# A change to a kernel

A Trainium2 kernel in raw Bass. Each change is traced through the code before it is run; then its result is given, and at the end why.

## The kernel

This version passes the check below. Parts that the changes do not touch are left out, as marked.

~~~python
import math
from contextlib import ExitStack
import numpy as np
import concourse.bass as bass
from concourse import mybir
F32 = mybir.dt.float32
F16 = mybir.dt.float16
U8 = mybir.dt.uint8
U32 = mybir.dt.uint32
ALU = mybir.AluOpType
ACT = mybir.ActivationFunctionType
AX = mybir.AxisListType.X
P = 128
B, L, D = 128, 64, 128
H = 16
DH = D // H
HH = H // 2
E, HID, G = 8, 256, 32
N = B * L
NT = N // P
U = 4
NS = NT // U
# ... lines 23 to 27 left out
VB = 32
J = H // 2
KTOP = 2
PAIRS = [(a, b) for a in range(E) for b in range(a + 1, E)]
NP = len(PAIRS)
# ... lines 33 to 39 stand in the diff
RW = 2 * D + E + 1
ROUND = float(1 << 23)
CH = 9
# ... lines 43 to 53 stand in the diff
    half = D // 2
    periods = np.float32(1.0) / np.float32(10000.0) ** (np.arange(half, dtype=np.float32) / np.float32(half))
    angles = np.arange(L, dtype=np.float32)[:, None] * periods[None, :].astype(np.float32)
    return np.stack([np.sin(angles), np.cos(angles)], axis=-1).reshape(L, D).astype(np.float32)
def build(nc, x, ctxT, mask, wqT, bq, wkT, bk, wvT, bv, woT, bo, wg1, bg1, wg2, w_in, w_out, out):
    pe_c = nc.inline_tensor(np.ascontiguousarray(position_encodings().T), name="pe_t")
    ident_c = nc.inline_tensor(np.eye(P, dtype=np.float32), name="ident")
# ... lines 61 to 70 left out
    ones_c = nc.inline_tensor(ones_cols, name="value_ones")
    tri_c = nc.inline_tensor((np.arange(P)[:, None] < np.arange(P)[None, :]).astype(np.float16), name="before")
# ... lines 73 to 84 stand in the diff
    fields = {k: np.broadcast_to(np.asarray(v, np.float32), (P, np.shape(v)[-1])) for k, v in fields.items()}
    ends = np.cumsum([v.shape[1] for v in fields.values()])
# ... lines 87 to 93 stand in the diff
    pad_c = nc.inline_tensor(padding, name="padding_rows")
    rows_d = nc.dram_tensor("routed_rows", [ROWS, RW], F32, kind="Internal").ap()
    x_r = x.rearrange("(t p) d -> p t d", p=P)
    with ExitStack() as ctx:
        def sb(name, shape, dt=F32):
            return ctx.enter_context(nc.sbuf_tensor(name, shape, dt))
        def sem(name):
            return ctx.enter_context(nc.semaphore(name))
        bank = [ctx.enter_context(nc.psum_tensor(f"bank{i}", [P, 512], F32)) for i in range(4)]
        W0, W1, XB, YB = bank
        S2, PT2 = (ctx.enter_context(nc.psum_tensor(n, [P, 1024], F32)) for n in ("scores", "probs_t"))
        SA, SB, PTA, PTB = S2[:, 0:512], S2[:, 512:1024], PT2[:, 0:512], PT2[:, 512:1024]
# ... lines 106 to 110 left out
        bvb_s, cvec = sb("bvb_s", [P, P]), sb("cvec", [P, D])
        pe_s, ident = sb("pe_s", [P, L]), sb("ident_s", [P, P])
        causal = sb("causal_s", [P, L])
        ones_s = sb("ones_s", [P, 2 * VB])
# ... lines 115 to 123 stand in the diff
        negmask = sb("negmask", [P, 2, 2 * U, L], F16)
        spread_s = sb("spread_s", [P, P], F16)
        stat1, mv1, rstd1 = sb("stat1", [P, U, 6]), sb("mv1", [P, U, 2]), sb("rstd1", [P, U])
        xn = sb("xn", [P, U, D])
# ... lines 128 to 142 left out
        rows = sb("rows", [P, RR, U, RW])
# ... lines 144 to 160 left out
        s_scat = [sem(f"rows_scattered{i}") for i in range(RR)]
        s_w = sem("weights_in")
        s_x, s_cx, s_m = ([sem(f"{n}{i}") for i in range(RING)] for n in ("x_loaded", "ctx_loaded", "mask_loaded"))
# ... lines 164 to 171 left out
        s_kx = [sem(f"keys_spread{i}") for i in range(2)]
        KXD = 16 * 2 * HH
        s_wg2z = sem("wg2_zeroed")
        s_w2, s_w3 = sem("attention_constants_in"), sem("routing_constants_in")
# ... lines 176 to 187 stand in the diff
        xb = sb("xb", [P, RX, RW])
        xbT = sb("xbT", [P, RH, BLK])
        hb = sb("hb", [P, RH, 4, BLK])
        gtmp, gate = sb("gtmp", [P, 2, E]), sb("gate", [P, RH, 2])
# ... lines 192 to 219 stand in the diff
            @block.sync
            def _(sp):
# ... lines 222 to 228 stand in the diff
                def spread_keys(par):
                    for h in range(H):
                        rows_of_head = slice(h * DH, (h + 1) * DH)
                        sp.dma_start(kx[rows_of_head, par, h % HH, :], kT[rows_of_head, par, :]
# ... lines 233 to 264 left out
                def body(s, i, par):
                    for u in range(U):
# ... lines 267 to 270 left out
                        if u == 3 and s < NS - 2:
                            sp.wait_ge(s_kev, s + 3)
                            sp.wait_ge(s_sc, 4 * s + 4)
# ... lines 274 to 298 stand in the diff
            @block.tensor
            def _(pe):
                def t_x(s):
                    pe.wait_ge(s_xn, s + 1)
                    for u in range(U):
                        last = nc.tensor.transpose(W0[:, u * P:(u + 1) * P], xn[:, u, :], ident[:, :])
                    last.then_inc(s_xt, 1)
# ... lines 306 to 363 left out
                def project_o(t):
                    if t:
                        pe.wait_ge(s_res, t)
                    pe.wait_ge(s_norm, t + 1)
                    nc.tensor.matmul(YB[:, 0:P], onT[:, t % 2, :], wo_s[:, :], start=True, stop=True).then_inc(s_y, 1)
# ... lines 369 to 384 left out
                def transpose_rows(r):
                    pe.wait_ge(s_xn2, r + 1)
                    for u in range(U):
                        last = nc.tensor.transpose(W1[:, u * P:(u + 1) * P], rows[:, r % RR, u, 0:D], ident[:, :])
                    last.then_inc(s_rt, 1)
                def gate_hidden(r):
                    pe.wait_ge(s_rte, r + 1)
                    for u in range(U):
                        last = nc.tensor.matmul(W1[u * G:(u + 1) * G, 0:P], wg1_s[:, :], xt2[:, u * P:(u + 1) * P],
                                                start=True, stop=True)
                    last.then_inc(s_rg, 1)
                def gate_logits(r):
                    pe.wait_ge(s_rge, r + 1)
                    nc.tensor.matmul(YB[:, 256:256 + U * E], hid_s[:, :], wg2_s[:, :, :].rearrange("p u e -> p (u e)"),
                                     start=True, stop=True).then_inc(s_rl, 1)
                def rank_tokens(r):
                    pe.wait_ge(s_sel, r + 1)
                    o, n = 288, 288 + U * NP
                    nc.tensor.matmul(YB[:, o:n], tri_s[:, :], sel16[:, :, :].rearrange("p u e -> p (u e)"),
                                     start=True, stop=False, skip_group_check=True)
                    for k in range(1, U):
                        nc.tensor.matmul(YB[:, o + k * NP:n], ones16[:, :],
                                         sel16[:, 0:U - k, :].rearrange("p u e -> p (u e)"),
                                         start=False, stop=False, skip_group_check=True)
                    for u in range(U):
# ... lines 410 to 415 stand in the diff
                        before = u or runs(s, 1)
# ... lines 417 to 432 left out
                        if u == 0 and runs(s, 2):
                            if runs(s, 0, NS - 2):
                                pe.wait_ge(s_kev, s + 2)
# ... lines 436 to 441 stand in the diff
                        if before:
                            if u > 1 or runs(s, 1):
                                pe.wait_ge(s_res, t - 1)
                            if u == 2 and runs(s, 2):
                                pe.wait_ge(s_lsh, s - 1)
                            if u == 0 and runs(s, 3):
                                pe.wait_ge(s_pch, CNT * (s - 3) + 2)
                            if u == 1 and runs(s, 2):
                                gate_logits(s - 2)
                            if u == 3 and runs(s, 2):
                                rank_tokens(s - 2)
                            project_o(t - 1)
                        if u == 0 and runs(s, 2):
# ... lines 455 to 481 stand in the diff
                        skip_runtime_bounds_check_because="made on the chip, zero and one for blocks that hold no rows")
                    return values
                def transposes(b):
                    pe.wait_ge(s_xb[b % RX], 16 * (b // RX + 1))
                    if b > 1:
                        pe.wait_ge(s_bte, b - 1)
                    nc.tensor.transpose(TBK[b % 2][:, 0:BLK], xb[:, b % RX, 0:D], ident[:, :]).then_inc(s_bt, 1)
                def up(b):
# ... lines 490 to 493 left out
                    for j in range(2):
                        for c in range(2):
                            last = nc.tensor.matmul(UBK[b % 2][:, (2 * j + c) * BLK:(2 * j + c + 1) * BLK],
# ... lines 497 to 499 left out
                def down(b, experts):
# ... lines 501 to 503 left out
                    for j in range(2):
                        for c in range(2):
                            last = nc.tensor.matmul(DBK[b % 2][:, j * D:(j + 1) * D], hb[:, b % RH, 2 * j + c, :],
                                                    wo[:, bass.ds(experts[j], 1), c, :].rearrange("p e d -> p (e d)"),
# ... lines 508 to 517 stand in the diff
                    for b in range(first, first + n):
                        if b + 1 < NB:
                            up(b + 1)
# ... lines 521 to 526 stand in the diff
                    act.wait_ge(s_k, s + 1)
                    nc.scalar.activation(kT[:, par, :], W1[:, :], ACT.Identity, bias=bk_s[:, :]).then_inc(s_kev, 1)
# ... lines 529 to 532 left out
                def v_evac(s):
# ... lines 534 to 537 left out
                    for b in range(2):
                        for p in range(2):
                            o = b * VB + p * DH
                            last = nc.scalar.activation(vx[p * 64:p * 64 + 64, s % 2, :, :, o:o + DH],
# ... lines 542 to 552 left out
                    act.dma_start(dst, src).then_inc(s_w2, 16)
# ... lines 554 to 560 stand in the diff
                    act.wait_ge(s_r2, r + 1)
                    for u in range(U):
                        last = nc.scalar.activation(rows[:, r % RR, u, 0:D], rows[:, r % RR, u, X1:X1 + D], ACT.Identity,
                                                    bias=shift2[:, u:u + 1], scale=rstd2[:, u:u + 1])
                    last = nc.scalar.activation(rows[:, r % RR, :, TOK], token_rows[:, r * U:(r + 1) * U], ACT.Copy)
                    last.then_inc(s_xn2, 1)
# ... lines 567 to 578 left out
                def xt2_evac(r):
                    act.wait_ge(s_rt, r + 1)
                    nc.scalar.activation(xt2[:, :], W1[:, :], ACT.Copy).then_inc(s_rte, 1)
                def gate_gelu(r):
                    act.wait_ge(s_rg, r + 1)
                    if runs(r, 1):
                        act.wait_ge(s_rl, r)
                    nc.scalar.activation(hid_s[:, :], W1[:, 0:P], ACT.Gelu, bias=bg1_s[:, :]).then_inc(s_rge, 1)
                def gate_exp(r):
                    act.wait_ge(s_lsh, r + 1)
                    nc.scalar.activation(ex[:, :, :], lg[:, :, :], ACT.Exp).then_inc(s_rex, 1)
                def body(s, i, par):
                    for u in range(U):
# ... lines 592 to 613 left out
                        if u == 3 and runs(s, 1):
                            ln2_norm(s - 1)
                for s in range(NS):
# ... lines 617 to 629 stand in the diff
                        act.wait_ge(s_dn, b - RH + 1)
# ... lines 631 to 637 stand in the diff
                        skip_runtime_bounds_check_because="made on the chip, zero and one for blocks that hold no rows")
                    return values
                def copy_w_in(b, experts):
                    if b >= RH:
                        act.wait_ge(s_up, b - RH + 1)
                    for j in range(2):
                        nc.scalar.copy(wi[:, b % RH, j, :],
# ... lines 645 to 656 stand in the diff
            @block.vector
            def _(dve):
# ... lines 659 to 665 stand in the diff
                        last = nc.vector.bn_aggr(mv1[:, u, :], stat1[:, u, :])
                    last.then_inc(s_stat, 1)
# ... lines 668 to 686 left out
                def normalise(t):
                    if t > 1:
                        dve.wait_ge(s_y, t - 1)
                    dve.wait_ge(s_pv, t + 1)
                    nc.vector.reciprocal(rden[:, :], XB[:, P:2 * P]).then_inc(s_rden, 1)
                    dve.wait_ge(s_rden, t + 1)
                    nc.vector.tensor_tensor(onT[:, t % 2, :], XB[:, 0:P], rden[:, :], ALU.mult).then_inc(s_norm, 1)
                def residual(t):
                    dve.wait_ge(s_y, t + 1)
                    dve.wait_ge(s_xres, t // U + 1)
# ... lines 697 to 703 stand in the diff
                    for u in range(U):
                        last = nc.vector.bn_stats(stat2[:, u, :], rows[:, r % RR, u, X1:X1 + D])
                    last.then_inc(s_st2, 1)
                def ln2_variance():
                    for u in range(U):
                        last = nc.vector.bn_aggr(mv2[:, u, :], stat2[:, u, :])
                    last.then_inc(s_mv2, 1)
# ... lines 711 to 721 left out
                    def link(n, ins):
                        ins.then_inc(s_ch, 1)
                        dve.wait_ge(s_ch, r * CH + n)
# ... lines 725 to 752 left out
                def count_tokens(r):
                    dve.wait_ge(s_rank, r + 1)
                    run = run_s[:, :]
                    nc.vector.tensor_tensor(rank[:, :, :], YB[:, 288:288 + U * NP].rearrange("p (u e) -> p u e", e=NP),
                                            run.unsqueeze(1).broadcast_to([P, U, NP]), ALU.add
                                            ).then_inc(s_pch, 1)
                    dve.wait_ge(s_pch, CNT * r + 1)
                    nc.vector.tensor_tensor(run, YB[:, 288 + U * NP:288 + (U + 1) * NP], run, ALU.add
                                            ).then_inc(s_pch, 1)
                def positions(r):
                    dve.wait_ge(s_pch, CNT * r + 2)
                    nc.vector.tensor_tensor(rank[:, :, :], rank[:, :, :], sel16[:, :, :], ALU.mult).then_inc(s_pch, 1)
                    dve.wait_ge(s_pch, CNT * r + 3)
# ... lines 766 to 816 stand in the diff
                nc.vector.memset(two_largest[:, :, :], -2.0).then_inc(s_two, 1)
                nc.vector.memset(cum[:, :, :], 0.0).then_inc(s_cum, 1)
# ... lines 819 to 822 left out
                nc.vector.tensor_scalar(bq_scaled[:, :], bq_s[:, :], SCALE, None, ALU.mult).then_inc(s_bqs, 1)
# ... lines 824 to 838 left out
                def body(s, i, par):
                    for u in range(U):
# ... lines 841 to 849 left out
                        if u == 0 and runs(s, 3):
                            dve.wait_ge(s_y, t - 1)
                            count_tokens(s - 3)
                        if u == 2 and runs(s, 2):
                            dve.wait_ge(s_y, t - 1)
# ... lines 855 to 860 stand in the diff
                            ln1_variance()
# ... lines 862 to 885 left out
                        if u == 3 and runs(s, 2):
# ... lines 887 to 914 stand in the diff
                        dve.wait_ge(s_up, b - RH + 1)
# ... lines 916 to 921 stand in the diff
                        dve.wait_ge(s_yb, b - RH + 1)
                    if b >= RY:
                        dve.wait_ge(s_ysc[b % RY], 16 * (b // RY))
                    nc.vector.tensor_tensor(gtmp[:, :, :],
                                            xb[:, b % RX, GATE:GATE + E].unsqueeze(1).broadcast_to([P, 2, E]),
                                            expert_oh[:, b, :, :], ALU.mult).then_inc(s_gm, 1)
                    nc.vector.tensor_copy(token_row[:, b % RY:b % RY + 1], xb[:, b % RX, TOK:TOK + 1]).then_inc(s_tok, 1)
                    dve.wait_ge(s_gm, b + 1)
                    nc.vector.reduce_sum(gate[:, b % RH, :], gtmp[:, :, :], AX).then_inc(s_gt, 1)
                def gated(b):
# ... lines 932 to 937 left out
                    nc.vector.scalar_tensor_tensor(out=yb[:, b % RY, :], in0=DBK[b % 2][:, D:2 * D],
                                                   scalar=gate[:, b % RH, 1:2], in1=part[:, b % 2, :],
                                                   op0=ALU.mult, op1=ALU.add).then_inc(s_yb, 1)
                xbT_evac(0)
                xbT_evac(1)
                for b in range(NB):
                    pick_gates(b)
# ... lines 945 to 950 stand in the diff
                    pool.wait_ge(s_cx[s % RING], 16 * (s // RING + 1))
                    if s:
                        pool.wait_ge(s_k, s)
                    nc.gpsimd.tensor_tensor(ctx_k[:, :].rearrange("p (b k) -> p b k", k=L),
                                            ctx_in[:, s % RING, :].rearrange("p (b k) -> p b k", k=L), pe_s[:, :].unsqueeze(1).broadcast_to([P, 2 * U, L]),
                                            ALU.add).then_inc(s_cp, 1)
                def rstd_1(s):
# ... lines 958 to 960 left out
                    nc.gpsimd.tensor_tensor(var1[:, :], mv1[:, :, 1], eps_s[:, :], ALU.add).then_inc(s_va1, 1)
                    nc.gpsimd.tensor_tensor(shift1[:, :], mv1[:, :, 0], minus_one[:, :], ALU.mult).then_inc(s_va1, 1)
                    pool.wait_ge(s_va1, 3 * s + 2)
                    nc.gpsimd.tensor_tensor(rstd1[:, :], var1[:, :], minus_half[:, :], ALU.pow).then_inc(s_va1, 1)
                    pool.wait_ge(s_va1, 3 * s + 3)
# ... lines 966 to 972 stand in the diff
                nc.gpsimd.memset(eps_s[:, :], EPS).then_inc(s_mh, 1)
# ... lines 974 to 996 left out
                def rows_complete(r):
                    pool.wait_ge(s_gate, r + 1)
                    pool.wait_ge(s_xn2, r + 1)
                    pool.wait_ge(s_pos, r + 1)
                def scatter_rows(r, tiles):
                    for u in tiles:
                        nc.gpsimd.indirect_dma_start(
                            out=rows_d, out_offset=bass.IndirectOffsetOnAxis(ap=pos[:, r % RR, u:u + 1], axis=0),
                            in_=rows[:, r % RR, u, :], in_offset=None).then_inc(s_scat[r % RR], 16)
                def body(s, i, par):
                    for u in range(U):
                        if u == 0:
                            if runs(s, 3):
                                rows_complete(s - 3)
                                scatter_rows(s - 3, (0,))
                        if u == 1:
# ... lines 1013 to 1019 stand in the diff
                                residual_bias(s + 1)
# ... lines 1021 to 1034 stand in the diff
                def scatter_out(b):
                    pool.wait_ge(s_tok, b + 1)
                    pool.wait_ge(s_yb, b + 1)
                    nc.gpsimd.indirect_dma_start(
                        out=out, out_offset=bass.IndirectOffsetOnAxis(ap=token_row[:, b % RY:b % RY + 1], axis=0),
                        in_=yb[:, b % RY, :], in_offset=None, bounds_check=N - 1, oob_is_err=False
                        ).then_inc(s_ysc[b % RY], 16)
                rows_complete(NS - 3)
# ... lines 1043 to 1052 stand in the diff
    import concourse.bacc as bacc
    from concourse.bass_utils import run_bass_kernel_spmd
# ... lines 1055 to 1071 left out
    ins = [nc.dram_tensor(n, a.shape, mybir.dt.from_np(a.dtype), kind="ExternalInput").ap() for n, a in arrays.items()]
# ... lines 1073 to 1076 left out
~~~

## The check

Each version is built for the chip and then run in the instruction-level simulator with its race detector on. The run must end, and the outputs must be finite and agree with the reference within bounds. A version can fail by a data race, a semaphore race, a deadlock, NaN or inf, wrong values, a read of memory that it has not written, or a refusal by the build. The simulator fills memory that was never written with NaN and refuses most reads of bytes that still belong to an earlier tile.

## Change 1, to the kernel above

~~~diff
--- before.py
+++ after.py
@@ -33,7 +33,11 @@
 BLK = P
 REG = N + BLK
 NB = (N + NP * (BLK - 1)) // BLK
-assert NB <= P
+EARLY = 13
+NA = 24
+assert NB <= P and NA * BLK <= EARLY * U * P - NP * (BLK - 1)
+PART_OF = (0, NA)
+NBS = (NA, NB - NA)
 IDLE_AT = NP * REG
 ROWS = IDLE_AT + BLK
 X1, GATE, TOK = D, 2 * D, 2 * D + E
@@ -43,11 +47,14 @@
 CNT = 4
 RING = 5
 RR = 4
+RR_X = 6
 GB = 4
-GROUPS = [(b, min(GB, NB - b)) for b in range(0, NB, GB)]
-RX = 8
+GROUPS = [(p, b, min(GB, PART_OF[p] + NBS[p] - b)) for p in range(2) for b in range(PART_OF[p], PART_OF[p] + NBS[p], GB)]
+PADS_BEFORE = (4, 5)
+RX = 10
 RH = 3
-RY = 6
+RY = 10
+SCATTER_AT = (4, 12)
 SHIFTS = (1, 2, 4, 8, 16)
 LEAD = SHIFTS[-1]
 def position_encodings():
@@ -73,12 +80,12 @@
     first_of, second_of = (np.array([q[i] for q in PAIRS], np.float32) for i in range(2))
     tile_no, row_no = np.arange(NT)[None, :], np.arange(P)[:, None]
     fields = {
-        "region": np.arange(NP) * REG,
         "experts": np.arange(E),
         "bits": 2 ** np.arange(E),
         "codes": 2 ** first_of + 2 ** second_of,
         "to_next": np.concatenate([np.diff(first_of, append=0.0), np.diff(second_of, append=1.0)]),
         "base": np.stack([BLK * np.arange(P), np.zeros(P), np.ones(P)], axis=1),
+        "first": np.arange(NP + 1) * REG,
         "row": row_no,
         "token": tile_no * P + row_no,
     }
@@ -87,7 +94,7 @@
     place = {k: slice(int(e) - v.shape[1], int(e)) for (k, v), e in zip(fields.items(), ends)}
     NR = int(ends[-1])
     routing_c = nc.inline_tensor(np.ascontiguousarray(np.concatenate(list(fields.values()), axis=1)), name="routing")
-    region_c = nc.inline_tensor(np.ascontiguousarray(fields["region"]), name="region_starts")
+    region_c = nc.inline_tensor(np.ascontiguousarray(fields["first"][:, 0:NP]), name="region_starts")
     next_c = nc.inline_tensor(np.ascontiguousarray(fields["to_next"]), name="expert_steps")
     padding = np.zeros((BLK, RW), np.float32)
     padding[:, TOK] = N + np.arange(BLK)
@@ -115,9 +122,9 @@
         wg1_s, bg1_s, wg2_s = sb("wg1_s", [D, G]), sb("bg1_s", [P, 1]), sb("wg2_s", [P, U, E])
         tri_s, ones16 = sb("tri_s", [P, P], F16), sb("ones16", [P, P], F16)
         run_s, routing = sb("run_s", [P, NP]), sb("routing_s", [P, NR])
-        region_s, experts_s, bits, codes, base, row_no, token_rows = (
-            routing[:, place[k]] for k in ("region", "experts", "bits", "codes", "base", "row", "token"))
-        x_all = sb("x_all", [P, NT, D])
+        experts_s, bits, codes, base, row_no, token_rows, first_row = (
+            routing[:, place[k]] for k in ("experts", "bits", "codes", "base", "row", "token", "first"))
+        x_in = sb("x_in", [P, RR_X, U, D])
         ctx_in = sb("ctx_in", [P, RING, U * P])
         mask_in = sb("mask_in", [P, RING, 2 * U, L], U8)
         ctx_k = sb("ctx_k", [P, U * P])
@@ -176,12 +183,13 @@
         NW, NW2, NW3 = 6, 7, 5 + 2 * U
         count, blocks_f = sb("count", [P, NP]), sb("blocks_f", [P, 2, NP])
         cum = sb("cum", [P, 2, LEAD + NP])
+        apart, taken, used = sb("apart", [P, NP]), sb("taken", [P, NP + 1]), sb("used", [P, NP])
         tails = sb("tails", [P, NP], U32)
         past = sb("past", [P, NP])
         to_next, moved = sb("to_next", [P, 3, NP]), sb("moved", [P, 3, NP])
         of_block = sb("of_block", [P, 3])
         spread_out = sb("spread_out", [P, 3, P])
-        row_table, expert_table = sb("row_table", [P, P], U32), sb("expert_table", [P, P, 2], U32)
+        row_table, expert_table = sb("row_table", [P, NB], U32), sb("expert_table", [P, NB, 2], U32)
         expert_oh = sb("expert_oh", [P, NB, 2, E])
         wi_all, wo = sb("wi_all", [P, E, HID]), sb("wo", [P, E, 2, D])
         wi = sb("wi", [P, RH, 2, HID])
@@ -192,28 +200,17 @@
         part = sb("part", [P, 2, D])
         yb = sb("yb", [P, RY, D])
         token_row = sb("token_row", [P, RY], U32)
-        s_tab, s_spread, s_tabp, s_tabd, s_wo, s_cum, s_tails, s_pad = (sem(n) for n in (
-            "table_chain", "table_spread", "table_in_psum", "tables_ready", "expert_weights_in", "cum_zeroed",
+        s_tab, s_of, s_used, s_spread, s_tabp, s_tabd, s_wo, s_cum, s_tails, s_pad = (sem(n) for n in (
+            "table_chain", "bins_found", "first_part_taken", "table_spread", "table_in_psum", "tables_ready", "expert_weights_in", "cum_zeroed",
             "tails_ready", "padding_stored"))
         s_xb = [sem(f"rows_loaded{i}") for i in range(RX)]
         s_wi = sem("w_in_copied")
         s_ysc = [sem(f"out_rows_scattered{i}") for i in range(RY)]
         s_tok, s_part = (sem(n) for n in ("token_rows_ready", "first_expert_added"))
-        PAD_SP, PAD_ACT = range(0, NP // 2), range(NP // 2, NP)
-        def pad_regions(engine, queue, bins):
-            for first in range(bins.start, bins.stop, NP // 4):
-                _, values = nc.values_load_multi_w_load_instructions(
-                    tails[0:1, first:first + NP // 4], engines=[engine], min_val=0, max_val=ROWS - BLK,
-                    skip_runtime_bounds_check_because="made on the chip by counting into existing regions")
-                for k in range(NP // 4):
-                    start = (first + k) * REG
-                    at = nc.s_assert_within(values[k], start, start + N,
-                                            skip_runtime_bounds_check_because="a region holds all tokens")
-                    queue.dma_start(rows_d[bass.ds(at, BLK), :], pad_c.ap()).then_inc(s_pad, 16)
         (s_bt, s_bte, s_up, s_gl, s_dn, s_gm, s_gt, s_yb) = (sem(n) for n in (
             "block_transposed", "xbT_ready", "up_in_psum", "gelu_ready", "down_in_psum", "gate_masked", "gate_picked",
             "yb_ready"))
-        TBK, UBK, DBK = [SA, SB], [PTA, PTB], [XB, W0]
+        TBK, UBK, DBK, TABLE = [SA, SB], [PTA, PTB], [XB, W0], [W0, W1]
         def runs(s, lo=0, hi=NS - 1):
             return not isinstance(s, int) or lo <= s <= hi
         with nc.Block() as block:
@@ -222,7 +219,9 @@
                 def load_ctx(s):
                     sp.dma_start(ctx_in[:, s % RING, :], ctxT[:, s * (U * P):(s + 1) * (U * P)]).then_inc(s_cx[s % RING], 16)
                 def load_x(s):
-                    sp.dma_start(x_all[:, s * U:(s + 1) * U, :], x_r[:, s * U:(s + 1) * U, :]).then_inc(s_x[s % RING], 16)
+                    if s >= RR_X:
+                        sp.wait_ge(s_res, U * (s - RR_X + 1))
+                    sp.dma_start(x_in[:, s % RR_X, :, :], x_r[:, s * U:(s + 1) * U, :]).then_inc(s_x[s % RING], 16)
                 def load_mask(s):
                     sp.dma_start(mask_in[:, s % RING, :, :], mask[s * 2 * U:(s + 1) * 2 * U, :].partition_broadcast(P)
                                  ).then_inc(s_m[s % RING], 16)
@@ -274,25 +273,41 @@
                             spread_keys(par)
                 for s in range(NS):
                     body(s, s // 2, s % 2)
+                def pad_regions(bins):
+                    for first in range(bins.start, bins.stop, NP // 4):
+                        _, values = nc.values_load_multi_w_load_instructions(
+                            tails[0:1, first:first + NP // 4], engines=[mybir.EngineType.SP], min_val=0, max_val=ROWS - BLK,
+                            skip_runtime_bounds_check_because="made on the chip by counting into existing regions")
+                        for k in range(NP // 4):
+                            start = (first + k) * REG
+                            at = nc.s_assert_within(values[k], start, start + N,
+                                                    skip_runtime_bounds_check_because="a region holds all tokens")
+                            sp.dma_start(rows_d[bass.ds(at, BLK), :].rearrange("(a r) w -> a (r w)", a=16),
+                                         pad_c.ap().rearrange("(a r) w -> a (r w)", a=16)).then_inc(s_pad, 16)
                 def load_group(g):
-                    first, n = GROUPS[g]
+                    p, first, n = GROUPS[g]
+                    if first == PART_OF[p]:
+                        sp.wait_ge(s_tabd, 3 * p + 1)
                     _, values = nc.values_load_multi_w_load_instructions(
                         row_table[0:1, first:first + n], engines=[mybir.EngineType.SP], min_val=0, max_val=ROWS - BLK,
                         skip_runtime_bounds_check_because="made on the chip from block numbers of existing regions")
-                    if g == 0:
-                        sp.wait_ge(s_pad, 16 * (NP + 1))
+                    if first == PART_OF[p]:
+                        if p:
+                            sp.wait_ge(s_pad, 16 * (NP + 1))
                         for i in range(RR):
-                            sp.wait_ge(s_scat[i], 16 * U * (NS // RR))
+                            sp.wait_ge(s_scat[i], 16 * U * len(range(i, NS if p else EARLY, RR)))
                     for k in range(n):
                         b = first + k
                         if b >= RX:
                             sp.wait_ge(s_bt, b - RX + 1)
                             sp.wait_ge(s_yb, b - RX + 1)
                         sp.dma_start(xb[:, b % RX, :], rows_d[bass.ds(values[k], BLK), :]).then_inc(s_xb[b % RX], 16)
-                sp.wait_ge(s_tails, 1)
-                pad_regions(mybir.EngineType.SP, sp, PAD_SP)
-                sp.wait_ge(s_tabd, 1)
                 for g in range(len(GROUPS)):
+                    if g in PADS_BEFORE:
+                        if g == PADS_BEFORE[0]:
+                            sp.wait_ge(s_tails, 1)
+                        half = PADS_BEFORE.index(g)
+                        pad_regions(range(half * NP // 2, (half + 1) * NP // 2))
                     load_group(g)
                 for i in range(RY):
                     sp.wait_ge(s_ysc[i], 16 * len(range(i, NB, RY)))
@@ -410,6 +425,11 @@
                         last = nc.tensor.matmul(YB[:, n:n + NP], ones16[:, :], sel16[:, u, :],
                                                 start=False, stop=(u == U - 1), skip_group_check=True)
                     last.then_inc(s_rank, 1)
+                def turn_table(p):
+                    pe.wait_ge(s_spread, p + 1)
+                    for k in range(3):
+                        last = nc.tensor.transpose(TABLE[p][:, k * P:(k + 1) * P], spread_out[:, k, :], ident[:, :])
+                    last.then_inc(s_tabp, 1)
                 def body(s, i, par):
                     for u in range(U):
                         t = s * U + u
@@ -436,6 +456,8 @@
                             transpose_rows(s - 2)
                         if u == 3 and runs(s, 0, NS - 2):
                             project_v(s + 1)
+                        if u == 2 and s == NS - 1:
+                            turn_table(0)
                         if u == 0:
                             pe.wait_ge(s_vev, s + 1)
                         values(t, u)
@@ -455,27 +477,33 @@
                             gate_hidden(s - 2)
                 for s in range(NS):
                     body(s, s // 2, s % 2)
+                pe.wait_ge(s_pch, CNT * (NS - 3) + 2)
+                project_o(NT - 1)
                 transpose_rows(NS - 2)
                 gate_hidden(NS - 2)
-                pe.wait_ge(s_pch, CNT * (NS - 3) + 2)
-                project_o(NT - 1)
-                pe.wait_ge(s_res, NT)
-                gate_logits(NS - 2)
-                pe.wait_ge(s_rge, NS - 1)
-                transpose_rows(NS - 1)
-                pe.wait_ge(s_lsh, NS - 1)
-                rank_tokens(NS - 2)
-                gate_hidden(NS - 1)
-                pe.wait_ge(s_pch, CNT * (NS - 2) + 2)
-                gate_logits(NS - 1)
-                pe.wait_ge(s_lsh, NS)
-                rank_tokens(NS - 1)
-                pe.wait_ge(s_spread, 1)
-                for k in range(3):
-                    last = nc.tensor.transpose(W1[:, k * P:(k + 1) * P], spread_out[:, k, :], ident[:, :])
-                last.then_inc(s_tabp, 1)
+                def last_gates(b):
+                    if b == 0:
+                        pe.wait_ge(s_res, NT)
+                        gate_logits(NS - 2)
+                    if b == 3:
+                        pe.wait_ge(s_rge, NS - 1)
+                        transpose_rows(NS - 1)
+                        pe.wait_ge(s_lsh, NS - 1)
+                        rank_tokens(NS - 2)
+                    if b == 5:
+                        gate_hidden(NS - 1)
+                    if b == 7:
+                        pe.wait_ge(s_pch, CNT * (NS - 2) + 2)
+                        gate_logits(NS - 1)
+                    if b == 10:
+                        pe.wait_ge(s_lsh, NS)
+                        rank_tokens(NS - 1)
+                    if b == 13:
+                        turn_table(1)
                 def experts_of(g):
-                    first, n = GROUPS[g]
+                    p, first, n = GROUPS[g]
+                    if first == PART_OF[p]:
+                        pe.wait_ge(s_tabd, 3 * p + 2)
                     _, values = nc.values_load_multi_w_load_instructions(
                         expert_table[0:1, first:first + n, :].rearrange("p b c -> p (b c)"),
                         engines=[mybir.EngineType.PE], min_val=0, max_val=E - 1,
@@ -508,10 +536,11 @@
                                                     start=(c == 0), stop=(c == 1))
                     last.then_inc(s_dn, 1)
                 pe.wait_ge(s_wo, 32)
-                pe.wait_ge(s_tabd, 2)
-                for g, (first, n) in enumerate(GROUPS):
+                pe.wait_ge(s_tabd, 3)
+                for g, (p, first, n) in enumerate(GROUPS):
                     experts = experts_of(g)
                     if g == 0:
+                        pe.wait_ge(s_sub, NT)
                         transposes(0)
                         up(0)
                         transposes(1)
@@ -521,6 +550,7 @@
                         if b + 2 < NB:
                             transposes(b + 2)
                         down(b, experts[2 * (b - first):2 * (b - first) + 2])
+                        last_gates(b)
             @block.scalar
             def _(act):
                 def k_evac(s, par):
@@ -554,7 +584,7 @@
                 def ln1_norm(s):
                     act.wait_ge(s_r1, s + 1)
                     for u in range(U):
-                        last = nc.scalar.activation(xn[:, u, :], x_all[:, s * U + u, :], ACT.Identity,
+                        last = nc.scalar.activation(xn[:, u, :], x_in[:, s % RR_X, u, :], ACT.Identity,
                                                     bias=shift1[:, u:u + 1], scale=rstd1[:, u:u + 1])
                     last.then_inc(s_xn, 1)
                 def ln2_norm(r):
@@ -617,13 +647,16 @@
                     body(s, s // 2, s % 2)
                 xt2_evac(NS - 2)
                 gate_gelu(NS - 2)
-                gate_exp(NS - 2)
-                ln2_norm(NS - 1)
-                xt2_evac(NS - 1)
-                gate_gelu(NS - 1)
-                gate_exp(NS - 1)
-                act.wait_ge(s_tails, 1)
-                pad_regions(mybir.EngineType.Activation, act, PAD_ACT)
+                def last_gates(b):
+                    if b == 0:
+                        gate_exp(NS - 2)
+                        ln2_norm(NS - 1)
+                    if b == 3:
+                        xt2_evac(NS - 1)
+                    if b == 5:
+                        gate_gelu(NS - 1)
+                    if b == 7:
+                        gate_exp(NS - 1)
                 def gelus(b):
                     act.wait_ge(s_up, b + 1)
                     if b >= RH:
@@ -631,7 +664,9 @@
                     nc.scalar.activation(hb[:, b % RH, :, :].rearrange("p c q -> p (c q)"), UBK[b % 2][:, :],
                                          ACT.Gelu).then_inc(s_gl, 1)
                 def experts_of(g):
-                    first, n = GROUPS[g]
+                    p, first, n = GROUPS[g]
+                    if first == PART_OF[p]:
+                        act.wait_ge(s_tabd, 3 * p + 2)
                     _, values = nc.values_load_multi_w_load_instructions(
                         expert_table[0:1, first:first + n, :].rearrange("p b c -> p (b c)"),
                         engines=[mybir.EngineType.Activation], min_val=0, max_val=E - 1,
@@ -645,12 +680,12 @@
                                        wi_all[:, bass.ds(experts[j], 1), :].rearrange("p e h -> p (e h)")
                                        ).then_inc(s_wi, 1)
                 act.wait_ge(s_wo, 32)
-                act.wait_ge(s_tabd, 2)
-                for g, (first, n) in enumerate(GROUPS):
+                for g, (p, first, n) in enumerate(GROUPS):
                     experts = experts_of(g)
                     for b in range(first, first + n):
                         if b > 1:
                             gelus(b - 2)
+                            last_gates(b - 2)
                         copy_w_in(b, experts[2 * (b - first):2 * (b - first) + 2])
                 gelus(NB - 2)
                 gelus(NB - 1)
@@ -659,7 +694,7 @@
                 def ln1_stats(s):
                     dve.wait_ge(s_x[s % RING], 16 * (s // RING + 1))
                     for u in range(U):
-                        last = nc.vector.bn_stats(stat1[:, u, :], x_all[:, s * U + u, :])
+                        last = nc.vector.bn_stats(stat1[:, u, :], x_in[:, s % RR_X, u, :])
                     last.then_inc(s_st1, 1)
                 def ln1_variance():
                     for u in range(U):
@@ -697,7 +732,7 @@
                     s, u = t // U, t % U
                     if u == 0 and runs(s, RR):
                         dve.wait_ge(s_scat[s % RR], 16 * U * (s // RR))
-                    nc.vector.tensor_tensor(rows[:, s % RR, u, X1:X1 + D], YB[:, 0:P], x_all[:, t, :], ALU.add
+                    nc.vector.tensor_tensor(rows[:, s % RR, u, X1:X1 + D], YB[:, 0:P], x_in[:, s % RR_X, u, :], ALU.add
                                             ).then_inc(s_res, 1)
                 def ln2_stats(r):
                     dve.wait_ge(s_res, 4 * r + 4)
@@ -766,51 +801,64 @@
                     nc.vector.reduce_sum(pos_f[:, :], rank[:, :, :], AX).then_inc(s_pch, 1)
                     dve.wait_ge(s_pch, CNT * r + 4)
                     nc.vector.tensor_copy(pos[:, r % RR, :], pos_f[:, :]).then_inc(s_pos, 1)
-                def make_tables():
-                    links = 0
-                    def link(ins):
-                        nonlocal links
-                        ins.then_inc(s_tab, 1)
-                        links += 1
-                    nc.vector.tensor_tensor(count[:, :], run_s[:, :], region_s, ALU.subtract).then_inc(s_tab, 1)
-                    dve.wait_ge(s_tab, 1)
-                    nc.vector.tensor_scalar(blocks_f[:, 0, :], count[:, :], 1.0 / BLK, (BLK - 1) / (2.0 * BLK),
+                LINKS = 13
+                def blocks_of_bins(p):
+                    done = LINKS * p
+                    nc.vector.tensor_tensor(count[:, :], run_s[:, :], first_row[:, 0:NP], ALU.subtract).then_inc(s_tab, 1)
+                    nc.vector.tensor_tensor(apart[:, :], first_row[:, 1:NP + 1], first_row[:, 0:NP], ALU.subtract
+                                            ).then_inc(s_tab, 1)
+                    dve.wait_ge(s_tab, done + 1)
+                    nc.vector.tensor_scalar(blocks_f[:, 0, :], count[:, :], 1.0 / BLK, (BLK - 1) / (2.0 * BLK) * (1 if p else -1),
                                             ALU.mult, ALU.add).then_inc(s_tab, 1)
-                    dve.wait_ge(s_tab, 2)
+                    dve.wait_ge(s_tab, done + 3)
                     nc.vector.tensor_scalar(blocks_f[:, 1, :], blocks_f[:, 0, :], ROUND, None, ALU.add).then_inc(s_tab, 1)
-                    dve.wait_ge(s_tab, 3)
-                    dve.wait_ge(s_cum, 1)
+                    dve.wait_ge(s_tab, done + 4)
                     nc.vector.tensor_scalar(cum[:, 0, LEAD:LEAD + NP], blocks_f[:, 1, :], ROUND, None, ALU.subtract
                                             ).then_inc(s_tab, 1)
-                    dve.wait_ge(s_tab, 4)
-                    nc.vector.tensor_scalar(to_next[:, 0, :], cum[:, 0, LEAD:LEAD + NP], -float(BLK), float(REG),
-                                            ALU.mult, ALU.add).then_inc(s_tab, 1)
+                    dve.wait_ge(s_tab, done + 5)
+                    nc.vector.scalar_tensor_tensor(out=to_next[:, 0, :], in0=cum[:, 0, LEAD:LEAD + NP], scalar=-float(BLK),
+                                                   in1=apart[:, :], op0=ALU.mult, op1=ALU.add).then_inc(s_tab, 1)
+                def ends_of_bins(p):
+                    done = LINKS * p
                     for i, k in enumerate(SHIFTS):
-                        dve.wait_ge(s_tab, 5 + i)
+                        dve.wait_ge(s_tab, done + 6 + i)
                         now, then = cum[:, i % 2, :], cum[:, 1 - i % 2, :]
                         nc.vector.tensor_tensor(then[:, LEAD:LEAD + NP], now[:, LEAD:LEAD + NP],
                                                 now[:, LEAD - k:LEAD - k + NP], ALU.add).then_inc(s_tab, 1)
-                    dve.wait_ge(s_tab, 10)
-                    nc.vector.tensor_tensor(past[:, :], cum[:, len(SHIFTS) % 2, LEAD:LEAD + NP],
-                                            row_no.broadcast_to([P, NP]), ALU.is_le).then_inc(s_tab, 1)
-                    dve.wait_ge(s_tab, 11)
+                    dve.wait_ge(s_tab, done + 11)
+                def bins_of_blocks(p):
+                    done = LINKS * p
+                    nc.vector.tensor_tensor(past[:, :], ends, row_no.broadcast_to([P, NP]), ALU.is_le).then_inc(s_tab, 1)
+                    dve.wait_ge(s_tab, done + 12)
                     nc.vector.tensor_tensor(moved[:, :, :], to_next[:, :, :],
                                             past[:, :].unsqueeze(1).broadcast_to([P, 3, NP]), ALU.mult).then_inc(s_tab, 1)
-                    dve.wait_ge(s_tab, 12)
-                    nc.vector.reduce_sum(of_block[:, :], moved[:, :, :], AX).then_inc(s_tab, 1)
-                    dve.wait_ge(s_tab, 13)
+                    dve.wait_ge(s_tab, done + 13)
+                    nc.vector.reduce_sum(of_block[:, :], moved[:, :, :], AX).then_inc(s_of, 1)
+                    dve.wait_ge(s_of, p + 1)
                     nc.vector.tensor_tensor(spread_out[:, :, :], of_block[:, :].unsqueeze(2).broadcast_to([P, 3, P]),
                                             base.unsqueeze(2).broadcast_to([P, 3, P]), ALU.add
                                             ).then_inc(s_spread, 1)
-                    dve.wait_ge(s_tabp, 1)
-                    nc.vector.tensor_scalar(row_table[:, :], W1[:, 0:P], float(IDLE_AT), None, ALU.min).then_inc(s_tabd, 1)
-                    nc.vector.tensor_copy(expert_table[:, :, :], W1[:, P:3 * P].rearrange("p (c b) -> p b c", c=2)
-                                          ).then_inc(s_tabd, 1)
-                    nc.vector.tensor_tensor(expert_oh[:, :, :, :],
-                                            W1[:, P:3 * P].rearrange("p (c b) -> p b c", c=2)[:, 0:NB, :].unsqueeze(3
-                                                                     ).broadcast_to([P, NB, 2, E]),
-                                            experts_s.unsqueeze(1).unsqueeze(1).broadcast_to([P, NB, 2, E]), ALU.is_equal
+                def write_tables(p):
+                    n, mine = NBS[p], slice(PART_OF[p], PART_OF[p] + NBS[p])
+                    experts = TABLE[p][:, P:3 * P].rearrange("p (c b) -> p b c", c=2)[:, 0:n, :]
+                    dve.wait_ge(s_tabp, p + 1)
+                    nc.vector.tensor_scalar(row_table[:, mine], TABLE[p][:, 0:n], first_row[:, 0:1], float(IDLE_AT),
+                                            ALU.add, ALU.min).then_inc(s_tabd, 1)
+                    nc.vector.tensor_copy(expert_table[:, mine, :], experts).then_inc(s_tabd, 1)
+                    nc.vector.tensor_tensor(expert_oh[:, mine, :, :], experts.unsqueeze(3).broadcast_to([P, n, 2, E]),
+                                            experts_s.unsqueeze(1).unsqueeze(1).broadcast_to([P, n, 2, E]), ALU.is_equal
                                             ).then_inc(s_tabd, 1)
+                def start_second_part():
+                    nc.vector.tensor_scalar(taken[:, :], cum[:, len(SHIFTS) % 2, LEAD - 1:LEAD + NP], float(NA), None, ALU.min
+                                            ).then_inc(s_used, 1)
+                    dve.wait_ge(s_used, 1)
+                    nc.vector.tensor_tensor(used[:, :], taken[:, 1:NP + 1], taken[:, 0:NP], ALU.subtract).then_inc(s_used, 1)
+                    dve.wait_ge(s_used, 2)
+                    dve.wait_ge(s_tabd, 1)
+                    nc.vector.scalar_tensor_tensor(out=first_row[:, 0:NP], in0=used[:, :], scalar=float(BLK),
+                                                   in1=first_row[:, 0:NP], op0=ALU.mult, op1=ALU.add).then_inc(s_used, 1)
+                    dve.wait_ge(s_used, 3)
+                ends = cum[:, len(SHIFTS) % 2, LEAD:LEAD + NP]
                 nc.vector.memset(kx[:, 0, :, :], 0.0).then_inc(s_kz, 1)
                 nc.vector.memset(wg2_s[:, :, :], 0.0).then_inc(s_wg2z, 1)
                 nc.vector.memset(ones16[:, :], 1.0).then_inc(s_zero, 1)
@@ -855,6 +903,15 @@
                             take_logits(s - 2)
                         if u == 0 and runs(s, 3):
                             positions(s - 3)
+                            if s == EARLY + 2:
+                                dve.wait_ge(s_cum, 1)
+                                blocks_of_bins(0)
+                        if u == 1 and s == EARLY + 2:
+                            ends_of_bins(0)
+                            bins_of_blocks(0)
+                        if u == 3 and s == EARLY + 2:
+                            write_tables(0)
+                            start_second_part()
                         if u == 1 and ahead:
                             dve.wait_ge(s_st1, s + 3)
                             dve.wait_ge(s_r1, s + 2)
@@ -887,28 +944,41 @@
                             select(s - 2)
                 for s in range(NS):
                     body(s, s // 2, s % 2)
+                normalise(NT - 1)
                 residual(NT - 2)
                 count_tokens(NS - 3)
                 positions(NS - 3)
-                normalise(NT - 1)
                 residual(NT - 1)
                 ln2_stats(NS - 1)
                 dve.wait_ge(s_st2, NS)
                 dve.wait_ge(s_r2, NS - 1)
                 ln2_variance()
-                for r in (NS - 2, NS - 1):
+                def choose(r):
                     take_logits(r)
                     gate_probs(r)
                     find_two_largest(r)
                     dve.wait_ge(s_ch, r * CH + 9)
                     select(r)
-                    count_tokens(r)
-                    if r == NS - 1:
-                        dve.wait_ge(s_pch, CNT * r + 2)
+                def last_gates(b):
+                    if b == 0:
+                        choose(NS - 2)
+                    if b == 3:
+                        count_tokens(NS - 2)
+                        positions(NS - 2)
+                    if b == 7:
+                        choose(NS - 1)
+                    if b == 10:
+                        count_tokens(NS - 1)
+                        dve.wait_ge(s_pch, CNT * (NS - 1) + 2)
                         nc.vector.tensor_copy(tails[:, :], run_s[:, :]).then_inc(s_tails, 1)
-                    positions(r)
-                make_tables()
-                dve.wait_ge(s_tabd, 3)
+                        positions(NS - 1)
+                    if b == 11:
+                        blocks_of_bins(1)
+                        ends_of_bins(1)
+                    if b == 12:
+                        bins_of_blocks(1)
+                    if b == 14:
+                        write_tables(1)
                 def xbT_evac(b):
                     dve.wait_ge(s_bt, b + 1)
                     if b >= RH:
@@ -916,6 +986,8 @@
                     nc.vector.tensor_copy(xbT[:, b % RH, :], TBK[b % 2][:, 0:BLK]).then_inc(s_bte, 1)
                 def pick_gates(b):
                     dve.wait_ge(s_xb[b % RX], 16 * (b // RX + 1))
+                    if b in PART_OF:
+                        dve.wait_ge(s_tabd, 3 * PART_OF.index(b) + 3)
                     if b:
                         dve.wait_ge(s_gt, b)
                     if b >= RH:
@@ -945,6 +1017,7 @@
                     if b + 2 < NB:
                         xbT_evac(b + 2)
                     gated(b)
+                    last_gates(b)
             @block.gpsimd
             def _(pool):
                 def add_positions(s):
@@ -966,7 +1039,7 @@
                     nc.gpsimd.tensor_tensor(shift1[:, :], shift1[:, :], rstd1[:, :], ALU.mult).then_inc(s_r1, 1)
                 def residual_bias(s):
                     pool.wait_ge(s_xn, s + 1)
-                    v = x_all[:, s * U:(s + 1) * U, :]
+                    v = x_in[:, s % RR_X, :, :]
                     nc.gpsimd.tensor_tensor(v, v, cvec[:, :].unsqueeze(1).broadcast_to([P, U, D]), ALU.add
                                             ).then_inc(s_xres, 1)
                 nc.gpsimd.memset(minus_half[:, :], -0.5).then_inc(s_mh, 1)
@@ -1013,7 +1086,7 @@
                             if runs(s, 0, NS - 3):
                                 rstd_1(s + 2)
                             if runs(s, 3):
-                                scatter_rows(s - 3, (1,))
+                                scatter_rows(s - 3, (1,) if s < NS - 1 else (1, 2))
                         if u == 2:
                             if runs(s, 0, NS - 2):
                                 pool.wait_ge(s_norm, s * U + 1)
@@ -1021,14 +1094,14 @@
                             if runs(s, 1):
                                 rstd_2(s - 1)
                             if runs(s, 3):
-                                scatter_rows(s - 3, (2,))
+                                scatter_rows(s - 3, (2,) if s < NS - 1 else (3,))
                         if u == 3 and runs(s, 0, NS - 4):
                             if runs(s, 2):
                                 pool.wait_ge(s_ch, (s - 2) * CH + 4)
                             else:
                                 pool.wait_ge(s_norm, s * U + 2)
                             add_positions(s + 3)
-                        if u == 3 and runs(s, 3):
+                        if u == 3 and runs(s, 3, NS - 2):
                             scatter_rows(s - 3, (3,))
                 for s in range(NS):
                     body(s, s // 2, s % 2)
@@ -1043,10 +1116,11 @@
                 scatter_rows(NS - 3, (0, 1))
                 rstd_2(NS - 1)
                 scatter_rows(NS - 3, (2, 3))
-                for r in (NS - 2, NS - 1):
-                    rows_complete(r)
-                    scatter_rows(r, range(U))
                 for b in range(NB):
+                    if b in SCATTER_AT:
+                        r = NS - 2 + SCATTER_AT.index(b)
+                        rows_complete(r)
+                        scatter_rows(r, range(U))
                     scatter_out(b)
 def kernel(x, ctx_1024, mask_BxS2_bk0, L0_xattn_Wq, L0_xattn_bq, L0_xattn_Wk, L0_xattn_bk, L0_xattn_Wv, L0_xattn_bv,
            L0_xattn_Wo, L0_xattn_bo, L0_ffn_wg1, L0_ffn_bg1, L0_ffn_wg2, L0_ffn_w_in, L0_ffn_w_out):
~~~

### Trace

1. Diff in order.
 - Constants: EARLY 13, NA 24, RR_X 6, RX 10, RY 10, GROUPS split by part, PADS_BEFORE (4, 5), SCATTER_AT (4, 12).
 - `routing`: field "region" becomes "first" (NP+1 wide).
 - SBUF: `x_all` becomes ring `x_in`; new `apart`, `taken`, `used`; tables cut to NB columns.
 - Semaphores `s_of`, `s_used` are new; TABLE = [W0, W1].
 - SP: load_x waits, pads all on SP, waits per part.
 - PE: turn_table, tail work moved to last_gates.
 - ACT and DVE: last_gates, tables made twice.
 - Pool: scatters moved.

2. Sizes. N = 8192, NT = 64, NS = 16, NP = 28, NB = 11748 // 128 = 91. The assert: 24*128 = 3072 <= 6656 - 3556 = 3100, true. NBS = (24, 67). The second part has at most 5120 remaining rows: (5120 + 3556) // 128 = 67 blocks, which fits. SBUF: `x_all` was 32 KiB per partition and `x_in` is 12 KiB; the additions are a few KiB, so the total shrinks.

3. x ring. load_x(s) waits `s_res >= U*(s-5)`, which means every residual of s-6 has read its slot. Residual waits `s_xres`, residual_bias waits `s_xn`, and so ln1's reads are also behind it. Can SP stall for ever there? The call site is left out. A lead of five steps would need only residuals of step s-1, while spread_keys already waits `s_sc` 4s+4 on the same queue.

4. Early tables. At s = 15, u = 0, DVE has counted r = 0..12, exactly 13 steps. The s_tab increments per part: count 1, apart 2, blocks 3 and 4, cum 5, to_next 6, five shifts to 11, past 12, moved 13; LINKS = 13 matches. Each consumer waits at least the producer's number (done+1, +3, +4, +5, +6+i, +11, +12, +13), and `s_of` p+1 guards spread_out. `cum` index LEAD-1 = 15 is zeroed padding, and `s_cum` is waited before blocks_of_bins(0).

5. Arithmetic of the floor. For p = 0 the value is count/128 - 127/256. Count 127 gives 0.496, rounding to 0; count 128 gives 0.504, rounding to 1. What of a small count? Count 0 gives -0.496, and 2^23 - 0.496 lies below 2^23, where fp32 spacing is 0.5; it becomes 8388607.5, so the block count is -0.5, not 0. The sum stays negative enough for that when count is below about 32. Such a bin would shift following starts by 64 rows and skip rows. The mean is 6656/28 = 238 per bin, so it needs a bin under about a seventh of the mean. The inputs are not printed; this is a data-dependent hazard.

6. Second part starts. `used` = difference of min(cum, 24), and first_row advances by 128*used after `s_tabd` 1, so row_table's scalar read of first_row[:,0:1] has finished. count(1) and apart(1) use the new starts, and first_row[NP] stays at IDLE_AT, so idle blocks clamp there. Padding goes at run_s, past all tokens, inside the original region.

7. s_tabd: three per part. SP waits 1 and 4, PE and ACT 2 and 5, pick_gates 3 and 6. All increments come from DVE in order.

8. W0 as TABLE[0]. turn_table(0) runs at s = 15, u = 2, after `s_spread` 1 from DVE u = 1; DVE reads at u = 3. PE's `s_tabd` 3 precedes any down into W0. Earlier W0 readers at s = 15 are in left-out code; the printed t_x for later steps does not run. W1 as TABLE[1]: its last reader is gate_gelu(15), and gate_logits(15) at block 7 waits `s_rge` 16 before turn_table(1) at 13.

9. Other banks at the switch. TBK uses the scores banks, covered by the new `s_sub` NT wait. PTA/PTB and XB are covered by project_o(63)'s `s_norm` 64. YB: count_tokens(13) is closed by `s_pch`, residual(63) by `s_res` NT before gate_logits(14); rank(14) waits `s_lsh` 15, logits(15) waits `s_pch` of 14, rank(15) waits `s_lsh` 16. The Trainium skill's PSUM page makes any same-bank overlap of two engines a collision, and each turn here is semaphore-ordered.

10. Is there a cycle in the interleave? Block 0: DVE choose(14) needs logits (PE last_gates(0), after down(0)) and gate_exp(14) (ACT iteration 2, after gelus(0)). Down(0) needs gelus(0), transposes(2) comes before it. Block 3: PE needs `s_xn2` 16 from ACT last_gates(0). Block 5: gate_hidden(15) needs `s_rte` from ACT iteration 5. Block 7: PE waits gate_gelu(15), at ACT iteration 7 after gelus(5); DVE waits gate_exp(15) at ACT iteration 9 after gelus(7), which down(7) needed already. Block 10: rank(15) after choose(15). Block 13: `s_spread` 2 from DVE 12. No engine waits on a later item of one that waits on it.

11. SP stall on `s_tails`. Groups 0..3 load blocks 0..15 first. The tails come from DVE at block 10, which needs xbT up to 12. Loaded blocks cover that, and block 15's load needs only `s_yb` 6. Closed. Pads complete before part 1 by `s_pad` 16*29.

12. Pool. Block 4 waits `s_pos` 15 (DVE block 3), block 12 waits `s_pos` 16 (DVE block 10). DVE pick_gates(10) needs scatter_out(0), pick_gates(14) needs scatter_out(4): RY 10 leaves room. At s = 15 tiles (0), (1,2), (3) cover all four.

13. DRAM. Part 0 waits s_scat for r < 13: slot 0 four rounds, others three, and residual's wait on the same semaphore keeps r = 13..15 from counting early. Part 0 blocks are full blocks below the early counts, so later scatters and pads touch other rows. Scatter against pads was already unordered with distinct rows.

14. Forecast: synchronization holds on the printed lines. The riskiest new access is the part 0 load from rows_d while later scatters run, closed by the `s_scat` wait on `EARLY` steps and full blocks only. The remaining danger is the -0.5 rounding for a bin under about 32 early tokens, giving wrong values; with a mean of 238 a reasonably balanced gate avoids it. A pass is expected, with that reserve.

Verdict before the run: it passes the check (chance of passing: 69 in 100).

### Result

The version produced NaN or inf.

~~~text
NonfiniteError: routed_rows has 33920 nan elements, 100%
~~~

## Trying a fix

Step 5 found it. The 33920 NaN elements are 128 rows of `RW` = 265, one whole block load from `routed_rows`: a bin under 32 early tokens likely got -0.5 blocks. `ROUND` must keep spacing 1 below itself too; changing the constant serves both parts.

~~~diff
--- before.py
+++ after.py
@@ -43,5 +43,5 @@
 X1, GATE, TOK = D, 2 * D, 2 * D + E
 RW = 2 * D + E + 1
-ROUND = float(1 << 23)
+ROUND = float(3 << 22)
 CH = 9
 CNT = 4
~~~

At 12582912 fp32 spacing is 1 on both sides, so -0.496 rounds to 0, 0.496 to 0 and 0.504 to 1. The ends no longer fall, and the 24 early blocks hold only written rows. No memory or semaphore changes. A left-out use of `ROUND` would likely still round. The remaining risk is a second fault in the tail's interleave that the stop hid. Chance of passing: 83 in 100.

The patched version passed the check.

The run bears out the rounding as the fault (the patched version was not run on a chip). The patch cures it and gives up nothing. "a bin under 32 early tokens" is one too few for this message: one short bin alone leaves each misplaced block at least partly written. By the same arithmetic, clamping `blocks_f[:, 0, :]` at 0 would also do (not run). Which bins were short is not shown.

## Why change 1 failed

The deciding rule is fp32 spacing: 0.5 just below 2^23 and 1 above it; the Trainium skill's VectorE page gives fp32 internal compute. Before the change the offset was always positive, which kept the sum at or above 2^23. The change made it negative for part 0. A chip would load wrong or stale rows too (not run), so the harm is real.

The trace in hindsight. Step 5 derived the right arithmetic and then set it aside; step 14 assumed "a reasonably balanced gate avoids it". Nothing printed bounds a bin's early count from below: 28 expert pairs share 6656 tokens, and the padding scheme is built for any count in a region.

Step 5 also understated the effect as "shift following starts by 64 rows and skip rows". `past` tests each bin alone. With two short bins in a row, such as ends 3, 2.5, 2.0, block 2 is past the third bin only, so its start is 2*128 + REG + 64: row 320 of the second region, which holds under 32 rows. That means NaN, and not just wrong values as step 14 said.

Step 13's "Part 0 blocks are full blocks below the early counts" holds only if every floor is right, and it was not tied back to step 5. The patched version makes that premise true. Step 6 rests on the same floor: a short bin's `used` can be -0.5, and its `first_row` then moves back 64 rows instead of advancing.

Step 9 puts the PSUM rule too widely. The page that it names sets a collision by bank and 32-partition quadrant, so two engines in different quadrants of one bank do not collide. This had no part in the failure.

To carry over. When a round-by-adding-a-large-constant sequence gains negative inputs, check the fp32 spacing just below the constant: 2^23 rounds to halves there, 3·2^22 to integers. If a later prefix search needs integer, non-decreasing ends, try one empty bin, and then two, both in a row and with full bins between them.
